# Retention, relative-bias softmax attention and channel-mix layer over eight batches

A Trainium2 kernel in Tile, and a series of changes to it. Each change is traced through the code, then its result is given.

For each of eight batches the kernel runs gated retention (`attn_a`), a channel-mix `ffn`, softmax attention with a relative position bias (`project_b`, `maxima`, `weigh`, `output_b`) and the `ffn` again. The code is written as generators: `front` traces `before(b)`, `first` loads heads and finds row maxima, `second` forms exponentials and weighted values, and `back` traces `after(b)`. The last loop advances `second` and `first` one step each and the two lanes by `N_FRONT` and `N_BACK` steps. TensorE fills PSUM tiles of the tags `misc`, `acc`, `p1` and `s2`, VectorE and ScalarE read them, GpSimd refines results in SBUF, and bf16 row stacks for queries and keys pass through DRAM. Data dependences and the limited slots of each tag order the work, and tiles of one tag are first written in code order, so the interleaving of the lanes matters.

## The inputs

The reference program's inputs, by name, type and shape:

~~~text
L0_attn_a_x: float32 [8, 1024, 256]
L0_attn_a_ln_w: float32 [256]
L0_attn_a_ln_b: float32 [256]
L0_attn_a_Wq: float32 [256, 256]
L0_attn_a_Wk: float32 [256, 256]
L0_attn_a_Wv: float32 [256, 512]
L0_attn_a_Wg: float32 [256, 512]
L0_attn_a_g_norm_w: float32 [128]
L0_attn_a_Wo: float32 [512, 256]
L0_attn_b_wq: float32 [256, 256]
L0_attn_b_bq: float32 [256]
L0_attn_b_wk: float32 [256, 256]
L0_attn_b_bk: float32 [256]
L0_attn_b_wv: float32 [256, 256]
L0_attn_b_bv: float32 [256]
L0_attn_b_wo: float32 [256, 256]
L0_attn_b_bo: float32 [256]
L0_attn_b_rel_bias: float32 [32, 16]
L0_ffn_W_r: float32 [256, 256]
L0_ffn_W_k: float32 [256, 256]
L0_ffn_W_v: float32 [256, 256]
L0_ffn_mu_r: float32 [256]
L0_ffn_mu_k: float32 [256]
~~~

## The kernel

This version passes the check below.

~~~python
from contextlib import ExitStack
import numpy as np
import concourse.bass as bass
import concourse.tile as tile
from concourse import mybir
from concourse._compat import with_exitstack
F32 = mybir.dt.float32
BF16 = mybir.dt.bfloat16
AF = mybir.ActivationFunctionType
ALU = mybir.AluOpType
AX = mybir.AxisListType
PSUM = bass.MemoryType.PSUM
DRAM = bass.MemoryType.DRAM
P = 128
B, T, D = 8, 1024, 256
NT = T // P
ND = D // P
HALF = 512
EPS = 1e-5
RH, RDK, RDV = 4, 64, 128
AH, AHD = 16, 16
NG = 4
NPAIR = AH // 2
NBUCK, MAXDIST = 32, 128
Q_PARTS, K_PARTS = (0, 0, 1, 1, 0, 2), (0, 1, 0, 1, 2, 0)
N_STEP = NT - 2
LEAD = 3
N_FRONT, N_BACK = 0.7, 0.6
ROW_SHIFT = 6 * AHD
ROW_STEP = ROW_SHIFT + 2
ROWS = ROW_STEP + 3 * N_STEP
NSTAT = ROWS - ROW_SHIFT
NU = 3 * P - 1
_C = {}
_at = 0
for _name, _n in (
    ("ident", P), ("mask", P), ("cos", NT * 32), ("sin", NT * 32), ("dec", 2 * RH), ("gc", RH // 2),
):
    _C[_name] = (_at, _at + _n)
    _at += _n
NCONST = _at
def constants():
    f = np.float32
    c = np.zeros((P, NCONST), f)
    def put(name, a):
        c[:, _C[name][0] : _C[name][1]] = a.reshape(P, -1)
    put("ident", np.eye(P, dtype=f))
    i = np.arange(P)
    put("mask", (i[None, :] >= i[:, None]).astype(f))
    inv = f(1.0) / f(10000.0) ** (np.arange(0, RDK, 2, dtype=f) / f(RDK))
    freqs = (np.arange(T, dtype=f)[:, None] * inv[None, :]).astype(f).astype(np.float64)
    tok = lambda a: a.astype(f).reshape(NT, P, 32).transpose(1, 0, 2)
    put("cos", tok(np.cos(freqs)))
    put("sin", tok(np.sin(freqs)))
    gamma = 1.0 - 2.0 ** (-5.0 - np.arange(RH))
    dec = np.concatenate(
        [gamma[None, :] ** (i[:, None] + 1.0) * RDK**-0.5, gamma[None, :] ** (-(i[:, None] + 1.0))],
        axis=1,
    )
    put("dec", dec.astype(f))
    gc = np.zeros((P, RH // 2), f)
    for pr in range(RH // 2):
        gc[:RDK, pr] = gamma[2 * pr] ** P
        gc[RDK:, pr] = gamma[2 * pr + 1] ** P
    put("gc", gc)
    stat = np.zeros((2, NSTAT, T), f)
    blk = np.arange(T) // P
    stat[1, 0:2] = 1.0
    for s in range(N_STEP):
        for part in range(3):
            r = 2 + 3 * s + part
            stat[0, r] = (blk >= s + 2)[::-1]
            stat[1, r] = blk == s
    far = np.zeros((NSTAT, 4), f)
    far[0:2, 3] = 1.0
    for s in range(N_STEP):
        for part in range(3):
            far[2 + 3 * s + part, part] = 1.0
    n = (NU - 1 - np.arange(NU)) - (P - 1)
    half = NBUCK // 2
    large = half + (
        np.log(np.maximum(n, 1).astype(f) / f(half)) / f(np.log(MAXDIST / half)) * f(NBUCK - half)
    ).astype(np.int32)
    bucket = np.maximum(np.where(n < half, n, np.minimum(large, NBUCK - 1)), 0)
    assert (bucket[n >= P] == NBUCK - 1).all()
    hot = np.zeros((NBUCK, NU), f)
    hot[bucket, np.arange(NU)] += 1.0
    hot[0] -= 1.0
    return {"c_main": c, "c_stat": stat, "c_far": far, "c_hot": hot}
def laid_out(inp):
    a = {k: np.asarray(v) for k, v in inp.items()}
    out = {"x": a["L0_attn_a_x"]}
    for k in ("Wq", "Wk", "Wv", "Wg", "Wo"):
        out["a_" + k] = a["L0_attn_a_" + k]
    chan = lambda v: v.reshape(ND, P).T
    out["a_ln"] = np.stack([chan(a["L0_attn_a_ln_w"]), chan(a["L0_attn_a_ln_b"])], axis=1)
    out["a_gn"] = a["L0_attn_a_g_norm_w"].reshape(P, 1)
    for k in ("W_r", "W_k", "W_v"):
        out["f_" + k] = a["L0_ffn_" + k].T
    out["f_mu"] = np.stack([chan(a["L0_ffn_mu_r"]), chan(a["L0_ffn_mu_k"])], axis=1)
    for k in ("wq", "wk", "wv", "wo"):
        out["b_" + k] = a["L0_attn_b_" + k].T
    out["b_bqk"] = np.stack([chan(a["L0_attn_b_bq"]), chan(a["L0_attn_b_bk"])], axis=1)
    out["b_bv"] = chan(a["L0_attn_b_bv"])
    out["b_bo"] = a["L0_attn_b_bo"].reshape(1, D)
    out["b_rel"] = a["L0_attn_b_rel_bias"]
    out.update(constants())
    return {k: np.ascontiguousarray(v) for k, v in out.items()}
@with_exitstack
def layer_kernel(ctx: ExitStack, tc: tile.TileContext, ap: dict, out: bass.AP):
    nc = tc.nc
    x = ap["x"]
    nc.scalar.add_instruction(
        mybir.InstLoadActFuncSet(
            name=nc.get_next_instruction_name(), act_func_set_id=0, ins=[], outs=[],
            engine=mybir.EngineType.Activation,
        )
    )
    cpool = ctx.enter_context(tc.tile_pool(name="const", bufs=1))
    psum = ctx.enter_context(tc.tile_pool(name="psum", bufs=2, space=PSUM))
    dram = ctx.enter_context(tc.tile_pool(name="dram", bufs=1, space=DRAM))
    def const(shape, name, dt=F32):
        return cpool.tile(shape, dt, tag=name, name=name)
    def misc(name):
        return psum.tile([P, HALF], F32, tag="misc", name=name, bufs=2)
    def mm(o, lhsT, rhs, start=True, stop=True):
        nc.tensor.matmul(o, lhsT, rhs, start=start, stop=stop)
    xpool = ctx.enter_context(tc.tile_pool(name="x", bufs=3))
    def load_x(b):
        xb = xpool.tile([P, NT, D], F32, tag="xb", name=f"x{b}")
        for n0 in range(0, NT, 2):
            nc.sync.dma_start(
                xb[:, n0 : n0 + 2, :],
                x[b, n0 * P : (n0 + 2) * P, :].rearrange("(n p) d -> p n d", p=P),
            )
        return xb
    cm = const([P, NCONST], "cm")
    nc.scalar.dma_start(cm, ap["c_main"])
    def part(name):
        return cm[:, _C[name][0] : _C[name][1]]
    ident, mask = part("ident"), part("mask")
    cos = part("cos").rearrange("p (n d) -> p n d", n=NT)
    sin = part("sin").rearrange("p (n d) -> p n d", n=NT)
    dec, gc = part("dec"), part("gc")
    xs = {}
    ln = const([P, 2, ND], "ln")
    nc.scalar.dma_start(ln, ap["a_ln"])
    wqk = const([P, ND, 2, D], "wqk")
    for s, k in enumerate(("a_Wq", "a_Wk")):
        nc.scalar.dma_start(wqk[:, :, s, :], ap[k].rearrange("(c p) n -> p c n", p=P))
    wv_a = const([P, ND, 2 * D], "wv_a")
    nc.scalar.dma_start(wv_a, ap["a_Wv"].rearrange("(c p) n -> p c n", p=P))
    wg_a = const([P, ND, 2 * D], "wg_a")
    nc.scalar.dma_start(wg_a, ap["a_Wg"].rearrange("(c p) n -> p c n", p=P))
    wo_a = const([P, RH, D], "wo_a")
    nc.scalar.dma_start(wo_a, ap["a_Wo"].rearrange("(h p) n -> p h n", p=P))
    gn = const([P, 1], "gn")
    nc.scalar.dma_start(gn, ap["a_gn"])
    nc.vector.tensor_scalar(wo_a, wo_a, gn, 0.5, ALU.mult, ALU.mult)
    mu = const([P, 2, ND], "mu")
    nc.sync.dma_start(mu, ap["f_mu"])
    wf = {}
    for k in ("W_r", "W_k", "W_v"):
        wf[k] = const([P, ND, D], k)
        nc.sync.dma_start(wf[k], ap["f_" + k].rearrange("(c p) n -> p c n", p=P))
    nc.vector.tensor_scalar(wf["W_v"], wf["W_v"], 0.5, None, ALU.mult)
    wb = {}
    for k in ("wq", "wk", "wv", "wo"):
        wb[k] = const([P, ND, D], "b" + k)
        nc.sync.dma_start(wb[k], ap["b_" + k].rearrange("(c p) n -> p c n", p=P))
    bqk = const([P, 2, ND], "bqk")
    nc.sync.dma_start(bqk, ap["b_bqk"])
    nc.vector.tensor_scalar(wb["wq"], wb["wq"], AHD**-0.5, None, ALU.mult)
    nc.vector.tensor_scalar(bqk[:, 0, :], bqk[:, 0, :], AHD**-0.5, None, ALU.mult)
    gcb = const([P, RH // 2, RDV], "gcb")
    nc.vector.memset(gcb, 1.0)
    for pr in range(RH // 2):
        nc.vector.tensor_scalar(gcb[:, pr, :], gcb[:, pr, :], gc[:, pr : pr + 1], None, ALU.mult)
    qblks = [const([P, RH // 2, 2, P], f"qblk{i}") for i in range(2)]
    for t in qblks:
        nc.gpsimd.memset(t, 0.0)
    mhalf = const([P, NT], "mhalf")
    nc.vector.memset(mhalf, -0.5)
    pms = [const([P, NT, 2, 4], f"pm{i}") for i in range(2)]
    for t in pms:
        nc.vector.memset(t, -3.0e38)
    NVA = 8
    vas = [const([P, NT, 4, AHD + 1], f"va{i}") for i in range(NVA)]
    for t in vas:
        nc.gpsimd.memset(t[:, :, :, AHD : AHD + 1], 1.0)
    acc = psum.tile([P, HALF], F32, tag="acc", name="acc", bufs=1)
    nc.vector.memset(acc, 0.0)
    stk = [
        [dram.tile([AH, ROWS, T], BF16, name=f"stk{i}{s}", tag=f"stk{i}{s}") for s in range(2)]
        for i in range(2)
    ]
    hank = const([P, AH, 2 * P], "hank")
    bo = const([P, D], "bo")
    with tc.tile_pool(name="setup", bufs=1) as sp:
        rel = sp.tile([NBUCK, AH], F32, name="rel")
        nc.gpsimd.dma_start(rel, ap["b_rel"])
        hot = sp.tile([NBUCK, NU], F32, name="hot")
        nc.gpsimd.dma_start(hot, ap["c_hot"])
        ups = misc("ups")
        mm(ups[:AH, :NU], rel, hot)
        usb = sp.tile([AH, NU], F32, name="usb")
        nc.vector.tensor_copy(usb, ups[:AH, :NU])
        ud = dram.tile([AH, NU], F32, name="ud")
        nc.gpsimd.dma_start(ud, usb)
        nc.gpsimd.dma_start(
            hank, bass.AP(tensor=ud.tensor, offset=ud.offset, ap=[[1, P], [NU, AH], [1, 2 * P]])
        )
        bv, bo1 = sp.tile([P, ND], F32, name="bv"), sp.tile([1, D], F32, name="bo1")
        nc.gpsimd.dma_start(bv, ap["b_bv"])
        nc.gpsimd.dma_start(bo1, ap["b_bo"])
        bps = misc("bps")
        for c in range(ND):
            mm(bps[0:1, :D], bv[:, c : c + 1], wb["wo"][:, c], c == 0, c == ND - 1)
        nc.vector.tensor_tensor(bo1, bo1, bps[0:1, :D], ALU.add)
        bod = dram.tile([1, D], F32, name="bod")
        nc.gpsimd.dma_start(bod, bo1)
        nc.gpsimd.dma_start(
            bo, bass.AP(tensor=bod.tensor, offset=bod.offset, ap=[[0, P], [1, D]])
        )
        stat = sp.tile([NSTAT, 2, T], F32, name="stat")
        nc.sync.dma_start(stat, ap["c_stat"].rearrange("s r t -> r s t"))
        far = sp.tile([NSTAT, 4], F32, name="far")
        nc.sync.dma_start(far, ap["c_far"])
        d31 = sp.tile([NSTAT, AH], F32, name="d31")
        d0 = sp.tile([NSTAT, AH], F32, name="d0")
        nc.gpsimd.dma_start(d31, ap["b_rel"][NBUCK - 1].partition_broadcast(NSTAT))
        nc.gpsimd.dma_start(d0, ap["b_rel"][0].partition_broadcast(NSTAT))
        nc.vector.tensor_tensor(d31, d31, d0, ALU.subtract)
        fac = sp.tile([NSTAT, AH], F32, name="fac")
        nc.vector.tensor_scalar(fac, d31, 0.0, far[:, 3:4], ALU.mult, ALU.add)
        for part in range(3):
            db = sp.tile([NSTAT, AH], BF16, name=f"db{part}")
            nc.vector.tensor_copy(db, d31)
            nc.vector.tensor_tensor(d31, d31, db, ALU.subtract)
            nc.vector.scalar_tensor_tensor(fac, db, far[:, part : part + 1], fac, ALU.mult, ALU.add)
        qr = sp.tile([NSTAT, T], BF16, name="qr")
        nc.vector.tensor_copy(qr, stat[:, 0])
        for h in range(AH):
            kr = sp.tile([NSTAT, T], BF16, name="kr", tag="kr", bufs=2)
            nc.vector.tensor_scalar(kr, stat[:, 1], fac[:, h : h + 1], None, ALU.mult)
            for i in range(2):
                nc.sync.dma_start(stk[i][0][h, ROW_SHIFT:, :], qr)
                nc.sync.dma_start(stk[i][1][h, ROW_SHIFT:, :], kr)
    work = ctx.enter_context(tc.tile_pool(name="work", bufs=2))
    def small(shape, name, bufs=2, dt=F32):
        return work.tile(shape, dt, tag=name, name=name, bufs=bufs)
    def w2k(name):
        return work.tile([P, HALF], F32, tag="w2k", name=name, bufs=10)
    def rstd(a, var, n, scale, eps, name):
        nc.vector.tensor_scalar(a, var, scale, eps, ALU.mult, ALU.add)
        y0 = small([P, n], name + "_y0")
        nc.gpsimd.tensor_tensor(y0, a, mhalf[:, :n], ALU.pow)
        t = small([P, n], name + "_t")
        nc.vector.scalar_tensor_tensor(t, a, -0.5, y0, ALU.mult, ALU.mult)
        nc.vector.tensor_tensor(t, t, y0, ALU.mult)
        y = small([P, n], name + "_y")
        nc.vector.scalar_tensor_tensor(y, t, 1.5, y0, ALU.add, ALU.mult)
        return y
    def stats(xb, name):
        st = small([P, NT, 6], "bst", 1)
        mv = small([P, NT, 2], name + "_mv")
        for n in range(NT):
            nc.vector.bn_stats(st[:, n, :], xb[:, n, :])
            nc.vector.bn_aggr(mv[:, n, :], st[:, n, :])
        a = small([P, NT], name + "_a")
        return mv, a, rstd(a, mv[:, :, 1], NT, 1.0, EPS, name)
    def normed(xb, mv, rs, n):
        z = small([P, D], "z", 3)
        nc.vector.tensor_scalar(
            z, xb[:, n, :], mv[:, n, 0:1], rs[:, n : n + 1], ALU.subtract, ALU.mult
        )
        return z
    def turn_two(zs, name):
        ps = misc(name).rearrange("p (c n t) -> p c n t", c=ND, n=2)
        for i, z in enumerate(zs):
            for c in range(ND):
                nc.tensor.transpose(ps[:, c, i, :], z[:, c * P : (c + 1) * P], ident)
        return ps.rearrange("p c n t -> p c (n t)")
    def attn_a(b, xb):
        mv, a1, rs1 = stats(xb, "a")
        v2 = small([P, NT], "a_v2")
        nc.vector.tensor_tensor(v2, mv[:, :, 1], rs1, ALU.mult)
        nc.vector.tensor_tensor(v2, v2, rs1, ALU.mult)
        a2 = small([P, NT], "a_a2")
        rs2 = rstd(a2, v2, NT, 1.0, EPS, "a2")
        rz = small([P, NT], "a_rz")
        nc.vector.tensor_tensor(rz, rs1, rs2, ALU.mult)
        s1, m1 = small([P, NT], "a_s1"), small([P, NT], "a_m1")
        nc.vector.tensor_scalar(s1, rs1, 1.0, None, ALU.add)
        nc.vector.tensor_tensor(m1, mv[:, :, 0], rs1, ALU.mult)
        yield
        S, nT = None, None
        for n in range(NT):
            i2 = n % 2
            if i2 == 0:
                zs = []
                for i in (n, n + 1):
                    zs.append(normed(xb, mv, rz, i))
                    nc.vector.tensor_scalar(
                        xb[:, i, :], xb[:, i, :], s1[:, i : i + 1], m1[:, i : i + 1],
                        ALU.mult, ALU.subtract,
                    )
                ps = turn_two(zs, "ntp")
                nT = small([P, ND, 2 * P], "nT", 1)
                for c in range(ND):
                    nc.scalar.activation(
                        nT[:, c], ps[:, c], AF.Identity,
                        scale=ln[:, 0, c : c + 1], bias=ln[:, 1, c : c + 1],
                    )
                yield
            def project(w, name):
                ps = misc(name)
                for c in range(ND):
                    mm(ps, nT[:, c, i2 * P : (i2 + 1) * P], w[:, c], c == 0, c == ND - 1)
                return ps
            qps = project(wqk.rearrange("p c s n -> p c (s n)"), "qps")
            q4 = qps.rearrange("p (h s d) -> p h s d", s=2, d=32)
            ta, tb = w2k("ta"), w2k("tb")
            nc.vector.tensor_tensor(
                ta.rearrange("p (g d) -> p g d", d=32), qps.rearrange("p (g d) -> p g d", d=32),
                cos[:, n, :].unsqueeze(1).to_broadcast([P, 16, 32]), ALU.mult,
            )
            sn = sin[:, n, :].unsqueeze(1).to_broadcast([P, 8, 32])
            a4 = ta.rearrange("p (h s d) -> p h s d", s=2, d=32)
            b4 = tb.rearrange("p (h s d) -> p h s d", s=2, d=32)
            for s in range(2):
                nc.vector.tensor_tensor(b4[:, :, s, :], q4[:, :, 1 - s, :], sn, ALU.mult)
            for s, op in ((0, ALU.subtract), (1, ALU.add)):
                nc.gpsimd.tensor_tensor(a4[:, :, s, :], a4[:, :, s, :], b4[:, :, s, :], op)
            ah = ta.rearrange("p (h d) -> p h d", d=RDK)
            nc.gpsimd.tensor_tensor(
                ah, ah, dec.unsqueeze(2).to_broadcast([P, 2 * RH, RDK]), ALU.mult
            )
            vps = project(wv_a, "vps")
            vs = w2k("vs")
            nc.scalar.copy(vs, vps)
            yield
            gps = project(wg_a, "gps")
            gs, eg = w2k("gs"), w2k("eg")
            nc.scalar.activation(eg, gps, AF.Tanh, scale=0.5)
            nc.vector.scalar_tensor_tensor(gs, eg, 1.0, gps, ALU.add, ALU.mult)
            tps = misc("tps").rearrange("p (k t) -> p k t", k=4)
            for k in range(4):
                nc.tensor.transpose(tps[:, k, :], ta[:, k * P : (k + 1) * P], ident)
            qb = qblks[n % 2]
            for hh in range(2):
                r = slice(hh * RDK, (hh + 1) * RDK)
                nc.scalar.copy(qb[r, :, hh, :], tps[r, 0:2, :])
            kT = small([P, 2, P], "kT")
            nc.scalar.copy(kT, tps[:, 2:4, :])
            yield
            aps = misc("aps")
            for pr in range(2):
                mm(aps[:, pr * 256 : (pr + 1) * 256], kT[:, pr, :],
                   qb[:, pr].rearrange("p h t -> p (h t)"))
            at = w2k("at")
            nc.vector.tensor_tensor(
                at.rearrange("p (h t) -> p h t", h=RH), aps.rearrange("p (h t) -> p h t", h=RH),
                mask.unsqueeze(1).to_broadcast([P, RH, P]), ALU.mult,
            )
            ops = misc("ops")
            for h in range(RH):
                o = ops[:, h * RDV : (h + 1) * RDV]
                mm(o, at[:, h * P : (h + 1) * P], vs[:, h * RDV : (h + 1) * RDV], True, S is None)
                if S is not None:
                    mm(o, qb[:, h // 2, h % 2, :], S[:, h // 2, :], False, True)
            yield
            ss = small([P, RH], "ss")
            junk = small([P, RDV], "junk", 1)
            for h in range(RH):
                nc.scalar.activation(
                    junk, ops[:, h * RDV : (h + 1) * RDV], AF.Square, accum_out=ss[:, h : h + 1]
                )
            nc.vector.tensor_tensor(gs, gs, ops, ALU.mult)
            ra = small([P, RH], "ao_a")
            rr = rstd(ra, ss, RH, 1.0 / RDV, EPS, "ao")
            g3 = gs.rearrange("p (h v) -> p h v", h=RH)
            nc.gpsimd.tensor_tensor(g3, g3, rr.unsqueeze(2).to_broadcast([P, RH, RDV]), ALU.mult)
            if n < NT - 1:
                sps = misc("sps").rearrange("p (r h v) -> p r h v", r=2, h=2)
                for pr in range(2):
                    mm(sps[:, pr].rearrange("p h v -> p (h v)"),
                       ta[:, 256 + pr * P : 256 + (pr + 1) * P], vs[:, pr * 256 : (pr + 1) * 256])
                S2 = small([P, RH // 2, RDV], "S")
                for hh in range(2):
                    r = slice(hh * RDK, (hh + 1) * RDK)
                    if S is None:
                        nc.vector.tensor_tensor(S2[r], gcb[r], sps[r, :, hh, :], ALU.mult)
                    else:
                        nc.vector.tensor_tensor(S2[r], S[r], sps[r, :, hh, :], ALU.add)
                if S is not None:
                    nc.gpsimd.tensor_tensor(S2, S2, gcb, ALU.mult)
                S = S2
            yield
            gtp = misc("gtp")
            for h in range(RH):
                nc.tensor.transpose(
                    gtp[:, h * P : (h + 1) * P], gs[:, h * RDV : (h + 1) * RDV], ident
                )
            gT = w2k("gT")
            nc.scalar.copy(gT, gtp)
            wps = misc("wps")
            for h in range(RH):
                mm(wps[:, :D], gT[:, h * P : (h + 1) * P], wo_a[:, h, :], h == 0, h == RH - 1)
            nc.vector.tensor_tensor(xb[:, n, :], xb[:, n, :], wps[:, :D], ALU.add)
            yield
    def ffn(b, xb, store):
        mv, _, rs = stats(xb, "f")
        yield
        last = None
        for t0 in range(0, T, HALF):
            zT = small([P, ND, HALF + 1], "zT", 1)
            if last is None:
                nc.gpsimd.memset(zT[:, :, 0:1], 0.0)
            else:
                nc.gpsimd.tensor_copy(zT[:, :, 0:1], last)
            for m in range(0, 4, 2):
                n = t0 // P + m
                ps = turn_two([normed(xb, mv, rs, i) for i in (n, n + 1)], "ftp")
                nc.scalar.copy(zT[:, :, 1 + m * P : 1 + (m + 2) * P], ps)
                yield
            last = small([P, ND, 1], "zlast")
            nc.gpsimd.tensor_copy(last, zT[:, :, HALF : HALF + 1])
            xr, xk = [], []
            for c in range(ND):
                prev, cur = zT[:, c, 0:HALF], zT[:, c, 1 : HALF + 1]
                k_, r_ = w2k("xk"), w2k("xr")
                nc.gpsimd.tensor_tensor(k_, cur, prev, ALU.subtract)
                nc.vector.scalar_tensor_tensor(r_, k_, mu[:, 0, c : c + 1], prev, ALU.mult, ALU.add)
                nc.scalar.activation(k_, k_, AF.Copy, scale=mu[:, 1, c : c + 1])
                nc.gpsimd.tensor_tensor(k_, k_, prev, ALU.add)
                xr.append(r_)
                xk.append(k_)
            yield
            ka = []
            for d in range(ND):
                kps = misc("kps")
                for c in range(ND):
                    mm(kps, wf["W_k"][:, c, d * P : (d + 1) * P], xk[c], c == 0, c == ND - 1)
                k_ = w2k("ka")
                nc.scalar.activation(k_, kps, AF.Relu)
                nc.gpsimd.tensor_tensor(k_, k_, k_, ALU.mult)
                ka.append(k_)
                yield
            for m in range(0, 4, 2):
                n = t0 // P + m
                er = w2k("er")
                rps, yps = misc("rps"), misc("yps")
                for ps, src, w in ((rps, xr, wf["W_r"]), (yps, ka, wf["W_v"])):
                    for i in range(2):
                        for c in range(ND):
                            mm(ps[:, i * D : (i + 1) * D],
                               src[c][:, (m + i) * P : (m + i + 1) * P], w[:, c],
                               c == 0, c == ND - 1)
                nc.scalar.activation(er, rps, AF.Tanh, scale=0.5)
                nc.vector.scalar_tensor_tensor(er, er, 1.0, yps, ALU.add, ALU.mult)
                xn = xb[:, n : n + 2, :].rearrange("p n d -> p (n d)")
                nc.gpsimd.tensor_tensor(xn, xn, er, ALU.add)
                if store:
                    nc.sync.dma_start(
                        out[b, n * P : (n + 2) * P, :].rearrange("(n p) d -> p n d", p=P),
                        xb[:, n : n + 2, :],
                    )
                yield
    def rows_of(s, b, blk, t0, p):
        d = stk[b % 2][s]
        return bass.AP(
            tensor=d.tensor, offset=d.offset + (8 * blk * ROWS + AHD * p) * T + t0,
            ap=[[ROWS * T, 8], [T, AHD], [1, HALF]],
        )
    def project_b(b, xb):
        mv, _, rs = stats(xb, "b")
        yield
        for hf in range(2):
            hT = small([P, ND, HALF], "hT", 1)
            for m in range(0, 4, 2):
                n = 4 * hf + m
                ps = turn_two([normed(xb, mv, rs, i) for i in (n, n + 1)], "btp")
                nc.scalar.copy(hT[:, :, m * P : (m + 2) * P], ps)
                yield
            for blk in range(2):
                for s, w in ((0, "wq"), (1, "wk")):
                    ps = misc("qkp")
                    for c in range(ND):
                        mm(ps, wb[w][:, c, blk * P : (blk + 1) * P], hT[:, c], c == 0, c == ND - 1)
                    pt = [small([P, HALF], f"qk{i}", 3, BF16) for i in range(3)]
                    step = slice(None, None, -1) if s == 0 else slice(None)
                    bias = bqk[:, s, blk : blk + 1]
                    nc.scalar.activation(pt[0][:, step], ps, AF.Identity, bias=bias)
                    res = w2k("res")
                    nc.vector.scalar_tensor_tensor(
                        res[:, step], ps, bias, pt[0][:, step], ALU.add, ALU.subtract
                    )
                    nc.gpsimd.tensor_scalar(pt[1], res, 1.0, 0.0, ALU.mult, ALU.add)
                    nc.gpsimd.tensor_tensor(pt[2], res, pt[1], ALU.subtract)
                    t0 = (1 - hf if s == 0 else hf) * HALF
                    for p, i in enumerate((Q_PARTS, K_PARTS)[s]):
                        nc.sync.dma_start(rows_of(s, b, blk, t0, p), pt[i])
                    yield
            for m in range(0, 4, 2):
                n = 4 * hf + m
                vps = misc("bvp")
                for i in range(2):
                    for c in range(ND):
                        mm(vps[:, i * D : (i + 1) * D], hT[:, c, (m + i) * P : (m + i + 1) * P],
                           wb["wv"][:, c], c == 0, c == ND - 1)
                v4 = vps.rearrange("p (n h d) -> p n h d", n=2, d=AHD)
                for g in range(NG):
                    nc.scalar.copy(
                        vas[(NG * b + g) % NVA][:, n : n + 2, :, 0:AHD], v4[:, :, 4 * g : 4 * g + 4, :]
                    )
                yield
    stacks = {}
    def load_head(b, h):
        q = work.tile([ROWS, T], BF16, tag="q", name="q", bufs=10)
        k = work.tile([ROWS, T], BF16, tag="k", name="k", bufs=10)
        for s, t in ((0, q), (1, k)):
            nc.sync.dma_start(t, stk[b % 2][s][h])
        stacks[b, h] = (q, k)
    def maxima(b, j):
        pm = pms[j % 2]
        junk = small([P, 2 * P], "jmax", 1)
        for qr in range(NT):
            qb = NT - 1 - qr
            for hf in range(2):
                for hh in range(2):
                    h = 2 * j + hh
                    q, k = stacks[b, h]
                    t = psum.tile([P, HALF], F32, tag="p1", name="p1", bufs=3)
                    mm(t, q[:, qr * P : (qr + 1) * P], k[:, hf * HALF : (hf + 1) * HALF])
                    near = [kb for kb in (qb - 1, qb) if kb >= 0 and kb // 4 == hf]
                    base = 0 if hf == 0 else 2
                    if near:
                        c0, c1 = (near[0] % 4) * P, (near[-1] % 4 + 1) * P
                        h0 = (near[0] - qb + 1) * P
                        nc.vector.tensor_tensor_reduce(
                            out=junk[:, : c1 - c0], in0=t[:, c0:c1],
                            in1=hank[:, h, h0 : h0 + c1 - c0],
                            scale=1.0, scalar=-3.0e38, op0=ALU.add, op1=ALU.max,
                            accum_out=pm[:, qr, hh, base : base + 1],
                        )
                        if c0 == 0:
                            rest = t[:, c1:]
                        elif c1 == HALF:
                            rest = t[:, :c0]
                        else:
                            rest = t.rearrange("p (a w) -> p a w", w=P)[:, 0:4:3, :]
                        nc.vector.tensor_reduce(
                            pm[:, qr, hh, base + 1 : base + 2], rest,
                            AX.X if len(rest.shape) == 2 else AX.XY, ALU.max,
                        )
                    else:
                        nc.vector.tensor_reduce(pm[:, qr, hh, base : base + 1], t, AX.X, ALU.max)
            yield
        mx = small([P, 2, NT], "mx")
        nc.vector.tensor_reduce(
            mx.rearrange("p h n -> p n h"), pm, AX.X, ALU.max, negate=True
        )
        ps = misc("mxp")
        nc.tensor.transpose(ps[: 2 * NT, :P], mx.rearrange("p h n -> p (h n)"), ident)
        mr = small([2 * NT, 2, P], "mr", 2, BF16)
        nc.vector.tensor_copy(mr[:, 0, :], ps[: 2 * NT, :P])
        nc.vector.tensor_tensor(mr[:, 1, :], ps[: 2 * NT, :P], mr[:, 0, :], ALU.subtract)
        md = dram.tile([2, NT, 2, P], BF16, name="md", tag="md", bufs=3)
        nc.sync.dma_start(md.rearrange("h n s t -> (h n) s t"), mr)
        for hh in range(2):
            q, _ = stacks[b, 2 * j + hh]
            nc.sync.dma_start(
                q[ROW_SHIFT : ROW_SHIFT + 2, :].rearrange("s (n t) -> s n t", n=NT),
                md[hh].rearrange("n s t -> s n t"),
            )
        yield
    ons = {}
    def weigh(b, g):
        if g == 0:
            ons[b] = work.tile([P, NT, D], F32, tag="on", name="on", bufs=1)
        on = ons[b]
        va = vas[(NG * b + g) % NVA]
        for hf in range(2):
            def values(kt, es):
                for j, e in enumerate(es):
                    mm(acc[32 * j : 32 * j + AHD + 1, :], va[:, kt, j, :], e, kt == 0, kt == NT - 1)
            last = None
            for kt in range(NT):
                es = []
                near = [qr for qr in (NT - 2 - kt, NT - 1 - kt) if qr >= 0 and qr // 4 == hf]
                for jj in range(4):
                    q, k = stacks[b, 4 * g + jj]
                    ps = psum.tile([P, HALF], F32, tag="s2", name="s2", bufs=2)
                    mm(ps, k[:, kt * P : (kt + 1) * P], q[:, hf * HALF : (hf + 1) * HALF])
                    if near:
                        c0, c1 = (near[0] % 4) * P, (near[-1] % 4 + 1) * P
                        h0 = (near[0] - (NT - 2 - kt)) * P
                        nc.vector.tensor_tensor(
                            ps[:, c0:c1], ps[:, c0:c1],
                            hank[:, 4 * g + jj, h0 : h0 + c1 - c0], ALU.add,
                        )
                    e = work.tile([P, HALF], F32, tag="e", name="e", bufs=6)
                    nc.scalar.activation(e, ps, AF.Exp)
                    es.append(e)
                if last is not None:
                    values(*last)
                last = (kt, es)
                yield
            values(*last)
            o = w2k("o")
            nc.scalar.copy(o, acc)
            tp = misc("otp")
            t4 = tp.rearrange("p (n h d) -> p n h d", n=4, d=32)
            for i in range(4):
                nc.tensor.transpose(tp[:, i * P : (i + 1) * P], o[:, i * P : (i + 1) * P], ident)
            ri = small([P, 4, 4], "ri")
            nc.vector.reciprocal(ri, t4[:, :, :, AHD])
            nc.vector.tensor_tensor(
                on[:, 4 * hf : 4 * hf + 4, 64 * g : 64 * g + 64].rearrange(
                    "p n (h d) -> p n h d", d=AHD
                ),
                t4[:, :, :, 0:AHD], ri.unsqueeze(3).to_broadcast([P, 4, 4, AHD]), ALU.mult,
            )
            yield
        weighed.add((b, g))
    weighed = set()
    def output_b(b, xb):
        nc.gpsimd.tensor_tensor(xb, xb, bo.unsqueeze(1).to_broadcast([P, NT, D]), ALU.add)
        on = ons[b]
        for n in range(0, NT, 2):
            qr = NT - 2 - n
            ps = turn_two([on[:, i, :] for i in (qr, qr + 1)], "obt")
            oT = w2k("oT").rearrange("p (c t) -> p c t", c=ND)
            nc.scalar.copy(oT[:, :, ::-1], ps)
            bps = misc("bop")
            for i in range(2):
                for c in range(ND):
                    mm(bps[:, i * D : (i + 1) * D], oT[:, c, i * P : (i + 1) * P], wb["wo"][:, c],
                       c == 0, c == ND - 1)
            xn = xb[:, n : n + 2, :].rearrange("p n d -> p (n d)")
            nc.vector.tensor_tensor(xn, xn, bps, ALU.add)
            yield
    def before(b):
        xs[b] = load_x(b)
        yield from attn_a(b, xs[b])
        yield from ffn(b, xs[b], False)
        yield from project_b(b, xs[b])
        ready.add(b)
    def after(b):
        while (b, NG - 1) not in weighed:
            yield
        yield from output_b(b, xs[b])
        yield from ffn(b, xs[b], True)
    ready = set()
    def run(gen, until=None):
        for _ in gen:
            if until is not None and until():
                break
    def lane(make):
        for b in range(B):
            yield from make(b)
    front, back = lane(before), lane(after)
    def all_maxima():
        for b in range(B):
            for j in range(NPAIR):
                if j == 0 and b not in ready:
                    run(front, lambda: b in ready)
                for h in (2 * j, 2 * j + 1):
                    load_head(b, h)
                yield from maxima(b, j)
    def all_weighed():
        for b in range(B):
            for g in range(NG):
                yield from weigh(b, g)
    first, second = all_maxima(), all_weighed()
    for _ in range(LEAD * (NT + 1)):
        next(first)
    owed_f = owed_b = 0.0
    for _ in second:
        next(first, None)
        owed_f += N_FRONT
        owed_b += N_BACK
        while owed_f >= 1.0:
            next(front, None)
            owed_f -= 1.0
        while owed_b >= 1.0:
            next(back, None)
            owed_b -= 1.0
    run(back)
def kernel(**inputs):
    import concourse.bacc as bacc
    from concourse.bass_utils import run_bass_kernel_spmd
    nc = bacc.Bacc("TRN2", target_bir_lowering=False, num_devices=1)
    arrays = {f"in_{k}": v for k, v in laid_out(inputs).items()}
    aps = {
        k[3:]: nc.dram_tensor(k, v.shape, mybir.dt.from_np(v.dtype), kind="ExternalInput").ap()
        for k, v in arrays.items()
    }
    out = nc.dram_tensor("out_0", (B, T, D), F32, kind="ExternalOutput").ap()
    with tile.TileContext(nc, schedule_with_timeline_sim=True) as tc:
        layer_kernel(tc, aps, out)
    r = run_bass_kernel_spmd(nc, [arrays], core_ids=[0])
    return r.results[0]["out_0"]
~~~

## The check

Each version is built for the chip and then run in the instruction-level simulator with its race detector on. The run must end, and the outputs must be finite and agree with the reference within bounds. A version can fail by a data race (a PSUM bank conflict among them), a semaphore race, a deadlock, NaN or inf, wrong values, a read of memory that it has not written, or a refusal by the build. The simulator fills memory that was never written with NaN and refuses most reads of bytes that still belong to an earlier tile. Tile gives a tile its slot at its first write; tiles of one tag take their slots in the order in which the code first writes them, while other ready work may be reordered; a deadlock over slots is found when the kernel is built.

## Change 1, to the kernel above

~~~diff
--- before.py
+++ after.py
@@ -24,8 +24,8 @@
 NBUCK, MAXDIST = 32, 128
 Q_PARTS, K_PARTS = (0, 0, 1, 1, 0, 2), (0, 1, 0, 1, 2, 0)
 N_STEP = NT - 2
-LEAD = 3
-N_FRONT, N_BACK = 0.7, 0.6
+LEAD = 2
+N_FRONT, N_BACK = 1.3, 0.6
 ROW_SHIFT = 6 * AHD
 ROW_STEP = ROW_SHIFT + 2
 ROWS = ROW_STEP + 3 * N_STEP
~~~

The change lowers `LEAD` from 3 to 2 and raises `N_FRONT` from 0.7 to 1.3, so `first` starts closer to `second` and the front lane advances faster. Two things are to be checked: whether `maxima` has loaded and finished the `stacks` of every head that `weigh` reads, and whether each `load_x` gets an `xb` slot whose earlier batch has already finished in `after`.

A `maxima` yields 9 times and a `weigh` 18, so each group of `second` is matched by two pairs of `first`. The 18 starting steps put heads 0 to 3 before `weigh(0, 0)`, and that lead stays. `before` yields 77 times; `run` forces `front` to its 155th yield at step 55 of `second`, so `load_x(3)` comes at step 114, past the end of `after(0)` at step 104. The first place holds, and the second holds for `load_x(3)`, the first load that must wait for a slot.

The lanes meet in `ffn`, where `zT` has one buffer. At step 94 `back` opens batch 0's second `zT`. At step 95 `front` opens batch 2's second `zT` with an `ftp`; `owed_b`, a binary sum of 0.6, stays just under 1.0. At step 96 `front` traces its second `ftp`, then `back` its second.

The two `misc` slots go to `front`'s `ftp` tiles, whose copies wait for the `zT` slot. `back` holds it until its second `ftp` is copied and read, and that tile waits for `misc`. The circle closes, so batch 0 never frees its `xb` slot for `load_x(3)`.

Verdict: it deadlocks.

Result: the version deadlocked.

~~~text
DeadlockException: Deadlock detected!
Tile x3_8419 (needed by I-8420, InstDMACopy from kernel.py::132) is waiting for a slot of tag 'xb' of pool 'x' (bufs=3); all of that tag's slots are held by x0_292, x1_1470, x2_4865.
Tile q_8669 (needed by I-8671, InstDMACopy from kernel.py::523) is waiting for a slot of tag 'q' (without tag= or offset=, a tile's tag is its name) of pool 'work' (bufs=10); all of that tag's slots are held by q_5929, q_5933, q_6533, q_6537, q_7089, q_7093, q_7605, q_7609, q_8126, q_8130.
Tile k_8670 (needed by I-8672, InstDMACopy from kernel.py::523) is waiting for a slot of tag 'k' (without tag= or offset=, a tile's tag is its name) of pool 'work' (bufs=10); all of that tag's slots are held by k_5930, k_5934, k_6534, k_6538, k_7090, k_7094, k_7606, k_7610, k_8127, k_8131.
[cut]
~~~

## Change 2, to the kernel above

~~~diff
--- before.py
+++ after.py
@@ -25,7 +25,7 @@
 Q_PARTS, K_PARTS = (0, 0, 1, 1, 0, 2), (0, 1, 0, 1, 2, 0)
 N_STEP = NT - 2
 LEAD = 3
-N_FRONT, N_BACK = 0.7, 0.6
+N_FRONT, N_BACK = 1.1, 0.6
 ROW_SHIFT = 6 * AHD
 ROW_STEP = ROW_SHIFT + 2
 ROWS = ROW_STEP + 3 * N_STEP
~~~

The change raises `N_FRONT` from 0.7 to 1.1, so the front lane takes more steps for each step of `weigh`. Two things are to be checked: whether the last use of the `xb` tile three batches earlier is still traced before the new batch's work that must wait for its slot, and whether `project_b` refills a `vas` buffer only after the `weigh` that reads it.

From its 155th yield, forced at step 46 of `second`, `front` takes 79.2 steps a batch against the 77 yields of `before`. `load_x(5)` is traced at step 255 and the last part of `after(2)` at step 247, so the slot's last use comes first.

`vas` has eight entries, so batches 2 and 4 share four. `project_b` of batch 4 first writes one at step 246, and `weigh(2, 3)` ends at step 216. Both places hold.

What decides is `ffn`, with one `zT` buffer and both lanes in it. `back` opens batch 2's `zT` at step 226; `front` opens batch 4's at 227 and waits for the slot. At step 229 both reach `last`, and `front` is advanced first, so its `zlast` tile precedes `back`'s in code order. `front` cannot write its `last` without its `zT`. `back` must write its own after that, and `back`'s `zT` is released only after that write has read it. The circle `zT`, `zlast`, `zT` closes, batch 2 never finishes, and `load_x(5)` gets no slot.

Verdict: it deadlocks.

Result: the version deadlocked.

~~~text
DeadlockException: Deadlock detected!
Tile zT_14892 (needed by I-14893, InstMemset from kernel.py::419) is waiting for a slot of tag 'zT' (without tag= or offset=, a tile's tag is its name) of pool 'work' (bufs=1); all of that tag's slots are held by zT_14842.
Tile x5_16419 (needed by I-16420, InstDMACopy from kernel.py::132) is waiting for a slot of tag 'xb' of pool 'x' (bufs=3); all of that tag's slots are held by x2_4683, x3_8591, x4_12506.
Tile z_15257 (needed by I-15258, InstTensorScalarPtr from kernel.py::274) is waiting for a slot of tag 'z' (without tag= or offset=, a tile's tag is its name) of pool 'work' (bufs=3); all of that tag's slots are held by z_15220, z_15222, z_15255.
[cut]
~~~

## Change 3, to the kernel above

~~~diff
--- before.py
+++ after.py
@@ -25,7 +25,7 @@
 Q_PARTS, K_PARTS = (0, 0, 1, 1, 0, 2), (0, 1, 0, 1, 2, 0)
 N_STEP = NT - 2
 LEAD = 3
-N_FRONT, N_BACK = 0.7, 0.6
+N_FRONT, N_BACK = 1.3, 0.6
 ROW_SHIFT = 6 * AHD
 ROW_STEP = ROW_SHIFT + 2
 ROWS = ROW_STEP + 3 * N_STEP
~~~

The change raises `N_FRONT` from 0.7 to 1.3 and leaves `LEAD` and `N_BACK` as they were. Two things are to be checked: whether `project_b` writes `stk[b % 2]` only after every `load_head` of the batch that held it, and whether the back lane frees an `xb` slot before the front lane's `load_x` and the `misc` tiles behind it need it.

Batch 2 reuses `stk[0]`: its first row writes come at step 94 of `second`, and `load_head` of batch 0's last pair comes at step 37. For batch 3 the steps are 153 against 109. The first place holds for these two, the reuses traced before `load_x(4)`.

`run` forces `front` to its 155th yield at step 46, and at 1.3 per step `load_x(4)`, in the 309th, falls at step 164. A second front step falls there too: `normed` of batch 4 and `ntp`, a `misc` tile. The three `xb` slots hold batches 1, 2 and 3. Then `back` traces part 12 of the 19 of `after(1)`, with `rps` and `yps`, also `misc`; part 19 comes at step 176.

`ntp` is transposed from batch 4's `z`, so it waits for `load_x(4)`, which waits for batch 1's slot. That slot is freed only after `rps` and `yps` have gone into `xb`. Both must be first written after `ntp`, their predecessor in `misc`. The circle `xb`, `misc`, `xb` closes, and the build deadlocks.

Verdict: it deadlocks.

Result: the version deadlocked.

~~~text
DeadlockException: Deadlock detected!
Tile x4_11657 (needed by I-11658, InstDMACopy from kernel.py::132) is waiting for a slot of tag 'xb' of pool 'x' (bufs=3); all of that tag's slots are held by x1_1470, x2_4683, x3_8188.
Tile zT_13789 (needed by I-13790, InstMemset from kernel.py::419) is waiting for a slot of tag 'zT' (without tag= or offset=, a tile's tag is its name) of pool 'work' (bufs=1); all of that tag's slots are held by zT_11842.
Tile q_12742 (needed by I-12744, InstDMACopy from kernel.py::523) is waiting for a slot of tag 'q' (without tag= or offset=, a tile's tag is its name) of pool 'work' (bufs=10); all of that tag's slots are held by q_10016, q_10020, q_10496, q_10500, q_11045, q_11049, q_11591, q_11595, q_12197, q_12201.
[cut]
~~~

## Change 4, to the kernel above

~~~diff
--- before.py
+++ after.py
@@ -531,7 +531,7 @@
                 for hh in range(2):
                     h = 2 * j + hh
                     q, k = stacks[b, h]
-                    t = psum.tile([P, HALF], F32, tag="p1", name="p1", bufs=3)
+                    t = psum.tile([P, HALF], F32, tag="p1", name="p1", bufs=2)
                     mm(t, q[:, qr * P : (qr + 1) * P], k[:, hf * HALF : (hf + 1) * HALF])
                     near = [kb for kb in (qb - 1, qb) if kb >= 0 and kb // 4 == hf]
                     base = 0 if hf == 0 else 2
@@ -642,6 +642,8 @@
             nc.vector.tensor_tensor(xn, xn, bps, ALU.add)
             yield
     def before(b):
+        while b - 3 not in ended and b >= 3:
+            yield
         xs[b] = load_x(b)
         yield from attn_a(b, xs[b])
         yield from ffn(b, xs[b], False)
@@ -652,7 +654,8 @@
             yield
         yield from output_b(b, xs[b])
         yield from ffn(b, xs[b], True)
-    ready = set()
+        ended.add(b)
+    ready, ended = set(), set()
     def run(gen, until=None):
         for _ in gen:
             if until is not None and until():
~~~

The change cuts the `p1` tag to two buffers and makes `before` yield until `after` has put batch `b - 3` into `ended`. Two things are to be checked: whether `run(front, ...)` always finds the awaited entry in `ended`, since it advances no other lane, and whether each `p1` tile's readers can finish without a third buffer.

At the first pair of a batch, `run` drives `front` on to the first yield of the next batch's `before`. The lane's own 0.7 × 72 = 50.4 steps never cover the 77 yields of a batch, so every gate is reached inside such a `run`. For batches 3 to 7 that is at steps 118, 190, 262, 334 and 406 of `second`. `after` yields 19 times once its group is weighed, at three steps in five, so `ended` receives batches 0 to 4 at steps 106, 177, 249, 321 and 392. Each entry is present 12 or more steps early; the new loop never yields, and the code order is that of the kernel above.

A `p1` tile has one writer, `mm(t, ...)`, and at most two readers, `tensor_tensor_reduce` and `tensor_reduce`. They write `junk` and `pm` and need no later `p1` tile. For its slot the third matmul waits only for the first tile's readers, traced before it, so two slots pass the tiles along. With `misc` 2, `acc` 1 and `s2` 2 the pool takes seven banks.

Verdict: it passes the check.

Result: the version passed the check.

## Change 5, to the kernel above

~~~diff
--- before.py
+++ after.py
@@ -591,7 +591,7 @@
                 near = [qr for qr in (NT - 2 - kt, NT - 1 - kt) if qr >= 0 and qr // 4 == hf]
                 for jj in range(4):
                     q, k = stacks[b, 4 * g + jj]
-                    ps = psum.tile([P, HALF], F32, tag="s2", name="s2", bufs=2)
+                    ps = psum.tile([P, HALF], F32, tag="s2", name="s2", bufs=3)
                     mm(ps, k[:, kt * P : (kt + 1) * P], q[:, hf * HALF : (hf + 1) * HALF])
                     if near:
                         c0, c1 = (near[0] % 4) * P, (near[-1] % 4 + 1) * P
~~~

The change gives the `s2` tag of score tiles in `weigh` three buffers where it had two. Two things are to be checked: whether the `misc`, `acc`, `p1` and `s2` tiles together fit the eight PSUM banks of a partition, and whether the six `e` buffers still suffice for the tiles that `values` reads one `kt` step late.

Every tile of the pool `psum` is `[P, HALF]` in `F32`: 512 × 4 bytes, 2 KiB per partition, one bank. The tags take `misc` 2, `acc` 1, `p1` 3 and, after the edit, `s2` 3. That is 9 banks, or 18 KiB per partition. The Trainium skill's page "PSUM — Partial Sum Buffer" gives a partition 8 banks of 2 KiB, 16 KiB in all. The three other tags already use 6, which leaves room for two `s2` buffers and no more. The pool cannot be placed, so the build refuses it before anything is scheduled.

In `weigh` each `kt` step writes four `e` tiles and then traces `values(*last)`, which reads the four of the step before. With six slots the first two new tiles find room, and the other two wait for the older ones. `values(*last)` needs only those older `e` tiles, `va` and `acc`, nothing of the current step, so it can go ahead and free them. That place holds, but the bank count stops the kernel first.

Verdict: the build refuses it.

Result: the version was refused by the build.

~~~text
ValueError: Not enough space for pool "psum" with 18 kb per partition, max_allocated=0 in MemoryType.PSUM. There was 8 banks left
  Pool allocated at kernel.py:120
  line 702, in kernel: layer_kernel(tc, aps, out)
~~~

## Change 6, to the kernel above

~~~diff
--- before.py
+++ after.py
@@ -24,8 +24,6 @@
 NBUCK, MAXDIST = 32, 128
 Q_PARTS, K_PARTS = (0, 0, 1, 1, 0, 2), (0, 1, 0, 1, 2, 0)
 N_STEP = NT - 2
-LEAD = 3
-N_FRONT, N_BACK = 0.7, 0.6
 ROW_SHIFT = 6 * AHD
 ROW_STEP = ROW_SHIFT + 2
 ROWS = ROW_STEP + 3 * N_STEP
@@ -142,7 +140,7 @@
     cos = part("cos").rearrange("p (n d) -> p n d", n=NT)
     sin = part("sin").rearrange("p (n d) -> p n d", n=NT)
     dec, gc = part("dec"), part("gc")
-    xs = {}
+    xs = {0: load_x(0)}
     ln = const([P, 2, ND], "ln")
     nc.scalar.dma_start(ln, ap["a_ln"])
     wqk = const([P, ND, 2, D], "wqk")
@@ -626,6 +624,8 @@
         weighed.add((b, g))
     weighed = set()
     def output_b(b, xb):
+        while (b, NG - 1) not in weighed:
+            yield
         nc.gpsimd.tensor_tensor(xb, xb, bo.unsqueeze(1).to_broadcast([P, NT, D]), ALU.add)
         on = ons[b]
         for n in range(0, NT, 2):
@@ -642,52 +642,55 @@
             nc.vector.tensor_tensor(xn, xn, bps, ALU.add)
             yield
     def before(b):
-        xs[b] = load_x(b)
         yield from attn_a(b, xs[b])
         yield from ffn(b, xs[b], False)
         yield from project_b(b, xs[b])
-        ready.add(b)
     def after(b):
-        while (b, NG - 1) not in weighed:
-            yield
         yield from output_b(b, xs[b])
         yield from ffn(b, xs[b], True)
-    ready = set()
-    def run(gen, until=None):
-        for _ in gen:
-            if until is not None and until():
-                break
-    def lane(make):
-        for b in range(B):
-            yield from make(b)
-    front, back = lane(before), lane(after)
-    def all_maxima():
-        for b in range(B):
-            for j in range(NPAIR):
-                if j == 0 and b not in ready:
-                    run(front, lambda: b in ready)
-                for h in (2 * j, 2 * j + 1):
-                    load_head(b, h)
+    def run(*gens):
+        for g in gens:
+            for _ in g:
+                pass
+    def weave(main, side, n_main, n_side):
+        owed = 0.0
+        for _ in main:
+            owed += n_side / n_main
+            while owed >= 1.0:
+                next(side, None)
+                owed -= 1.0
+        run(side)
+    def both(a, b):
+        for _ in a:
+            yield
+            next(b, None)
+            yield
+        yield from b
+    groups = [(b, g) for b in range(B) for g in range(NG)]
+    def scores(i):
+        if i < len(groups):
+            b, g = groups[i]
+            for h in range(4 * g, 4 * g + 4):
+                load_head(b, h)
+            for j in (2 * g, 2 * g + 1):
                 yield from maxima(b, j)
-    def all_weighed():
-        for b in range(B):
-            for g in range(NG):
-                yield from weigh(b, g)
-    first, second = all_maxima(), all_weighed()
-    for _ in range(LEAD * (NT + 1)):
-        next(first)
-    owed_f = owed_b = 0.0
-    for _ in second:
-        next(first, None)
-        owed_f += N_FRONT
-        owed_b += N_BACK
-        while owed_f >= 1.0:
-            next(front, None)
-            owed_f -= 1.0
-        while owed_b >= 1.0:
-            next(back, None)
-            owed_b -= 1.0
-    run(back)
+    def period(b):
+        for g in range(-1, NG - 1):
+            i = NG * b + g
+            yield from both(weigh(*groups[i]) if i >= 0 else iter(()), scores(i + 1))
+    def beside(b):
+        if b + 1 < B:
+            xs[b + 1] = load_x(b + 1)
+            yield from attn_a(b + 1, xs[b + 1])
+        if b > 0:
+            yield from after(b - 1)
+        if b + 1 < B:
+            yield from ffn(b + 1, xs[b + 1], False)
+            yield from project_b(b + 1, xs[b + 1])
+    run(before(0))
+    for b in range(B):
+        weave(period(b), beside(b), 140, 112)
+    run(weigh(*groups[-1]), after(B - 1))
 def kernel(**inputs):
     import concourse.bacc as bacc
     from concourse.bass_utils import run_bass_kernel_spmd
~~~

The change replaces the paced `front` and `back` lanes with a `weave` of `period` and `beside` for each batch, and loads batch 0's `x` early. Two things are to be checked: whether the single `on` buffer can pass from `output_b` of one batch to `weigh` of the next without a circular wait, and whether ten `q` and `k` buffers cover the heads that `scores` and `weigh` hold together.

`on` has one slot. A `weigh` step takes two yields of `period(b)`, so `weigh(b - 1, 3)` finishes `ons[b - 1]` at yield 35 and `weigh(b, 0)` first writes `ons[b]` at yield 53. The side makes 0.8 steps per yield and spends 45 on `attn_a`, so for `b` 1 to 6 the four parts of `output_b` fall at yields 58 to 62.

The write of `ons[b]` waits there with its `otp` in one of the two `misc` slots. No other `otp` comes before yield 71, and each `misc` tile traced in between, `obt` and `bop` included, is read out without a later one. One slot carries them all, and `on` is freed. In `period(7)`, which has no `attn_a` beside it, the loop on `weighed` holds `output_b` to yields 37 to 40, before yield 53.

`scores(i + 1)` loads four heads while `weigh(i)` reads four, 8 of the 10 `q` and `k` slots. Group `i - 1` had its last reads traced in the `both` before, so its slots come free.

Verdict: it passes the check.

Result: the version passed the check.

## Change 7, to the kernel above

~~~diff
--- before.py
+++ after.py
@@ -531,7 +531,7 @@
                 for hh in range(2):
                     h = 2 * j + hh
                     q, k = stacks[b, h]
-                    t = psum.tile([P, HALF], F32, tag="p1", name="p1", bufs=3)
+                    t = psum.tile([P, HALF], F32, tag="p1", name="p1", bufs=2)
                     mm(t, q[:, qr * P : (qr + 1) * P], k[:, hf * HALF : (hf + 1) * HALF])
                     near = [kb for kb in (qb - 1, qb) if kb >= 0 and kb // 4 == hf]
                     base = 0 if hf == 0 else 2
~~~

The change cuts the `p1` tag of score tiles in `maxima` from three PSUM buffers to two. Two things are to be checked: whether every reader of a `p1` tile can finish without waiting on a later `p1` tile, and whether `pm` still holds every block's maximum when `mx` is reduced from it.

Each `qr` step of `maxima` makes four `p1` tiles, each written by one `mm(t, ...)`. A tile's readers are a `tensor_tensor_reduce` and a `tensor_reduce`, or one `tensor_reduce` where `near` is empty. They read `hank` beside the tile and write `junk` and `pm`; none needs a later `p1` tile. The third matmul waits for the first tile's readers, which are traced before it, so two slots pass the 32 tiles of a pair along. No other tag's order in the code changes, and the pool falls to 2 + 1 + 2 + 2 = 7 banks.

`pm` is one of two constant tiles, chosen by `j % 2` and filled with -3.0e38 at setup. `near` depends only on `qr` and `hf`, so every pair writes the same columns, and the columns that no pair writes keep -3.0e38. A block's maximum is in `pm` before its `p1` slot is handed on. The reduce into `mx` reads all of `pm`, so it waits for all eight `qr` steps, and pair `j + 2` overwrites `pm` only after that read.

Verdict: it passes the check.

Result: the version passed the check.

## Change 8, on top of change 6

~~~diff
--- before.py
+++ after.py
@@ -24,6 +24,8 @@
 NBUCK, MAXDIST = 32, 128
 Q_PARTS, K_PARTS = (0, 0, 1, 1, 0, 2), (0, 1, 0, 1, 2, 0)
 N_STEP = NT - 2
+LEAD = 3
+N_FRONT, N_BACK = 0.7, 0.6
 ROW_SHIFT = 6 * AHD
 ROW_STEP = ROW_SHIFT + 2
 ROWS = ROW_STEP + 3 * N_STEP
@@ -624,8 +626,6 @@
         weighed.add((b, g))
     weighed = set()
     def output_b(b, xb):
-        while (b, NG - 1) not in weighed:
-            yield
         nc.gpsimd.tensor_tensor(xb, xb, bo.unsqueeze(1).to_broadcast([P, NT, D]), ALU.add)
         on = ons[b]
         for n in range(0, NT, 2):
~~~

The change removes the loop in which `output_b` yields until `(b, NG - 1)` is in `weighed`, and restores the constants `LEAD`, `N_FRONT` and `N_BACK`, which nothing reads. Two things are to be checked: whether the closing `run` traces the last `weigh` before `after(B - 1)`, and whether in every `period` the `weave` traces all of `weigh(b - 1, NG - 1)` before `output_b` reads `ons[b - 1]`.

The closing line is `run(weigh(*groups[-1]), after(B - 1))`, and `run` exhausts one generator before it takes the next. `weigh(7, 3)` is traced whole before `output_b` reads `ons[7]`. The first place holds.

In `period(b)` the first 36 yields belong to `weigh(b - 1, 3)` and `scores`; the writes to columns 192 to 255 of `ons[b - 1]` are traced at yields 17 and 35. `beside` makes 0.8 steps per yield. For `b` 1 to 6 the 45 steps of `attn_a` come first, so `output_b` starts at yield 58, after both writes. In `beside(7)` the test `b + 1 < B` is false, and `after(6)` is the first work. With nothing left to wait on, its four `output_b` parts are traced at yields 2 to 5.

They transpose all 256 columns of `ons[6]` before group 3 has written any. The single `on` buffer last held batch 5, so columns 192 to 255 carry batch 5's heads 12 to 15, finite but wrong. They go through `wb["wo"]` into batch 6's output.

Verdict: it gives wrong values.

Result: the version gave wrong values.

~~~text
output 0 (8, 1024, 256): relative error 1.722e-01 (under 2e-2 is asked for); farthest at (6, 545, 210): -1.1376841068267822 for 6.213833332061768
~~~
